# A change to a kernel

A Trainium2 kernel in Tile for eight cores. Each change is traced through the code before it is run; then its result is given, and at the end why.

## The inputs

From the reference program:

~~~python
kernel_name = 'mk_hybrid_d1_jaxref_r4_cbfbf7'
_drawn_inputs = setup_float32
def setup_float32(seed: int=0):
    np.random.seed(seed)
    _w = jnp.asarray
    def _L0_attn_a_setup():
        import jax, jax.numpy as jnp
        import numpy as np
        D_MODEL = 256
        N_HEAD = 16
        SEQ = 512
        BATCH = 2
        key = jax.random.key(0)
        x = jax.random.normal(key, (BATCH, SEQ, D_MODEL), dtype=jnp.float32)
        return {'x': x}
    _L0_attn_a_in = _L0_attn_a_setup()
    def _L0_attn_b_setup():
        import jax, jax.numpy as jnp
        import numpy as np
        B, S, D = (4, 512, 256)
        GAMMA = 1.0
        key = jax.random.key(0)
        ks = jax.random.split(key, 9)
        scale = 1.0 / np.sqrt(D)
        return {'x': jax.random.normal(ks[0], (B, S, D), dtype=jnp.float32), 'Wq': jax.random.normal(ks[1], (D, D), dtype=jnp.float32) * scale, 'bq': jax.random.normal(ks[2], (D,), dtype=jnp.float32) * 0.01, 'Wk': jax.random.normal(ks[3], (D, D), dtype=jnp.float32) * scale, 'bk': jax.random.normal(ks[4], (D,), dtype=jnp.float32) * 0.01, 'Wv': jax.random.normal(ks[5], (D, D), dtype=jnp.float32) * scale, 'bv': jax.random.normal(ks[6], (D,), dtype=jnp.float32) * 0.01, 'Wo': jax.random.normal(ks[7], (D, D), dtype=jnp.float32) * scale, 'bo': jax.random.normal(ks[8], (D,), dtype=jnp.float32) * 0.01}
    _L0_attn_b_in = _L0_attn_b_setup()
    def _L0_ffn_setup():
        import jax, jax.numpy as jnp
        import numpy as np
        B, T, D, F_FF, E, K = (8, 512, 256, 1024, 8, 2)
        key = jax.random.key(0)
        ks = jax.random.split(key, 6)
        s = 1.0 / np.sqrt(D)
        return {'x': jax.random.normal(ks[0], (B, T, D), jnp.float32), 'Wr': jax.random.normal(ks[1], (D, E), jnp.float32) * s, 'W1': jax.random.normal(ks[2], (E, D, F_FF), jnp.float32) * s, 'b1': jax.random.normal(ks[3], (E, F_FF), jnp.float32) * 0.01, 'W2': jax.random.normal(ks[4], (E, F_FF, D), jnp.float32) * (1.0 / np.sqrt(F_FF)), 'b2': jax.random.normal(ks[5], (E, D), jnp.float32) * 0.01}
    _L0_ffn_in = _L0_ffn_setup()
    _d = {'L0_attn_a_x': _L0_attn_a_in['x'], 'L0_attn_b_Wq': _L0_attn_b_in['Wq'], 'L0_attn_b_bq': _L0_attn_b_in['bq'], 'L0_attn_b_Wk': _L0_attn_b_in['Wk'], 'L0_attn_b_bk': _L0_attn_b_in['bk'], 'L0_attn_b_Wv': _L0_attn_b_in['Wv'], 'L0_attn_b_bv': _L0_attn_b_in['bv'], 'L0_attn_b_Wo': _L0_attn_b_in['Wo'], 'L0_attn_b_bo': _L0_attn_b_in['bo'], 'L0_ffn_Wr': _L0_ffn_in['Wr'], 'L0_ffn_W1': _L0_ffn_in['W1'], 'L0_ffn_b1': _L0_ffn_in['b1'], 'L0_ffn_W2': _L0_ffn_in['W2'], 'L0_ffn_b2': _L0_ffn_in['b2']}
    _x0 = _d['L0_attn_a_x']
    _d['L0_attn_a_x'] = jax.random.normal(jax.random.fold_in(jax.random.key(0), 1), (2, 2048, 256), dtype=_x0.dtype)
    del _x0
    return _d
def setup_float32(seed=0):
    import zlib
    import numpy as np
    out = dict(_drawn_inputs(seed))
    spreads = {}
    factors = {'L0_attn_b_bv': 7.633, 'L0_attn_b_bo': 8.0, 'L0_ffn_b1': 8.0, 'L0_ffn_b2': 6.736}
    for name, (base, spread) in spreads.items():
        noise = np.random.default_rng([zlib.crc32(name.encode()), seed]).standard_normal(out[name].shape)
        drawn = base * np.exp(spread * noise) if base else spread * noise
        out[name] = jnp.asarray(drawn.astype(out[name].dtype))
    for name, factor in factors.items():
        out[name] = (out[name] * factor).astype(out[name].dtype)
    return out
def setup_inputs():
    return {k: jnp.asarray(v).astype(jnp.bfloat16) for k, v in setup_float32(0).items()}
~~~

## The kernel

This version passes the check below. Parts that the changes do not touch are left out, as marked.

~~~python
from contextlib import ExitStack
import concourse.bass as bass
import concourse.tile as tile
from concourse import mybir
from concourse.libnrt import CoreAddress, get_dma_mask_from_physical, logical_to_physical_core_id
from concourse.masks import make_identity
F32 = mybir.dt.float32
BF = mybir.dt.bfloat16
U32 = mybir.dt.uint32
AF = mybir.ActivationFunctionType
ALU = mybir.AluOpType
AX = mybir.AxisListType
ET = mybir.EngineType
P = 128
EPS = 1e-5
GROUPS = [list(range(8))]
def input_shard_spec():
    return {"L0_attn_a_x": ("core_a", None, None)}
def peer(arm, rank):
    phys = logical_to_physical_core_id(arm.logical - arm.logical % 8 + rank, arm.node_id_4)
    ca = CoreAddress.from_physical(phys)
    return ca, get_dma_mask_from_physical(int(arm) % 128, phys)
def kernel(tc, ins, outs):
    nc = tc.nc
    with tc.tile_pool(name="const", bufs=1) as cp, tc.tile_pool(name="work", bufs=2) as wp, tc.tile_pool(
        name="psum", bufs=2, space=bass.MemoryType.PSUM
    ) as pp, tc.manual_schedule(engines={ET.PE, ET.DVE, ET.Activation, ET.Pool, ET.SP}):
        body(tc, nc, ins, outs[0], cp, wp, pp)
def body(tc, nc, ins, out, cp, wp, pp):
    x_in = ins["L0_attn_a_x"]
    def big():
        return pp.tile([P, 2, 512], F32, name="big", tag="big", bufs=2)
    def sm(shape, dtype=F32, name="sm"):
        return pp.tile(shape, dtype, name=name, tag="sm", bufs=2)
    def accb(shape, dtype=F32, name="acc"):
        return pp.tile(shape, dtype, name=name, tag="acc", bufs=2)
    xb = cp.tile([P, 16, 256], BF, name="xb")
# ... lines 38 to 43 left out
    xo = [cp.tile([P, 2, 256], BF, name=f"xo{i}") for i in range(2)]
# ... lines 45 to 52 left out
    def xq(q):
        return xo[q // 2][:, q % 2, :]
    wq = cp.tile([P, 2, 256], BF, name="wq")
    wk = cp.tile([P, 2, 256], BF, name="wk")
    wv = cp.tile([P, 2, 256], BF, name="wv")
    wo = cp.tile([P, 2, 256], BF, name="wo")
    for t_, n_ in ((wq, "Wq"), (wk, "Wk"), (wv, "Wv"), (wo, "Wo")):
        nc.sync.dma_start(out=t_[:], in_=ins["L0_attn_b_" + n_].rearrange("(k p) n -> p k n", p=P))
    brow = cp.tile([1, 3, 256], BF, name="brow")
    for i_, n_ in enumerate(("bq", "bk", "bo")):
        nc.sync.dma_start(out=brow[:, i_, :], in_=ins["L0_attn_b_" + n_].rearrange("(o n) -> o n", o=1))
    bvT = cp.tile([P, 2], BF, name="bvT")
    bdT = cp.tile([P, 4], BF, name="bdT")
    with nc.allow_non_contiguous_dma(reason="256-element bias vectors onto partitions"):
        nc.sync.dma_start(out=bvT[:], in_=ins["L0_attn_b_bv"].rearrange("(k p) -> p k", p=P))
        nc.sync.dma_start(out=bdT[:, 0:2], in_=ins["L0_attn_b_bq"].rearrange("(k p) -> p k", p=P))
        nc.sync.dma_start(out=bdT[:, 2:4], in_=ins["L0_attn_b_bk"].rearrange("(k p) -> p k", p=P))
    wr = cp.tile([P, 2, 8], BF, name="wr")
    nc.sync.dma_start(out=wr[:], in_=ins["L0_ffn_Wr"].rearrange("(k p) e -> p k e", p=P))
    b1r = cp.tile([64, P], BF, name="b1r")
    nc.sync.dma_start(out=b1r[:], in_=ins["L0_ffn_b1"].rearrange("e (f p) -> (e f) p", p=P))
    b2r = cp.tile([8, 256], BF, name="b2r")
    nc.sync.dma_start(out=b2r[:], in_=ins["L0_ffn_b2"][:, :])
    W1 = cp.tile([P, 8 * 2048], BF, name="W1")
    W2 = cp.tile([P, 8 * 2048], BF, name="W2")
# ... lines 78 to 86 left out
    epst = cp.tile([P, 1], F32, name="epst")
    nc.gpsimd.memset(epst[:], EPS)
    ident = cp.tile([P, P], BF, name="ident")
    make_identity(nc, ident[:])
    hm = cp.tile([P, 8], F32, name="hm")
# ... lines 92 to 98 left out
    allmask = cp.tile([P, 4, 32], BF, name="allmask")
# ... lines 100 to 104 left out
    zeros = cp.tile([P, 272], BF, name="zeros")
    nc.gpsimd.memset(zeros[:], 0.0)
    V = [cp.tile([P, 16, 17], BF, name=f"V{k}") for k in range(16)]
    for k in range(16):
        nc.gpsimd.memset(V[k][:, :, 16:17], 1.0)
    PZ = {off: cp.tile([P, 8, 128], BF, name=f"PZ{off}") for off in (32, 64, 96)}
    mhalf = cp.tile([P, 4], F32, name="mhalf")
    nc.gpsimd.memset(mhalf[:], -0.5)
    mask = cp.tile([P, 32], BF, name="mask")
    rlA = cp.tile([P, 2, 4, 8], F32, name="rlA")
    rlC = cp.tile([P, 4], F32, name="rlC")
    def ln_stats(src, nm, bufs, act=False):
        n = len(src)
        st = wp.tile([P, n, 6], F32, name="st" + nm, tag="st" + nm, bufs=bufs)
        mv = wp.tile([P, n, 2], F32, name="mv" + nm, tag="mv" + nm, bufs=bufs)
        for i, s in enumerate(src):
            nc.vector.bn_stats(out=st[:, i, :], in_=s)
            nc.vector.bn_aggr(out=mv[:, i, :], in_=st[:, i, :])
        rs = wp.tile([P, n], F32, name="rs" + nm, tag="rs" + nm, bufs=bufs)
        if act:
            nc.scalar.activation(out=rs[:], in_=mv[:, :, 1], func=AF.Ln, bias=epst[:], scale=1.0)
            nc.scalar.activation(out=rs[:], in_=rs[:], func=AF.Exp, scale=-0.5)
        else:
            nc.gpsimd.tensor_scalar(out=rs[:], in0=mv[:, :, 1], scalar1=EPS, scalar2=None, op0=ALU.add)
            nc.gpsimd.tensor_tensor(out=rs[:], in0=rs[:], in1=mhalf[:, 0:n], op=ALU.pow)
        return mv, rs
    def normalize(dst, src, mv, rs, i=0):
        nc.vector.tensor_scalar(
            out=dst, in0=src, scalar1=mv[:, i, 0:1], scalar2=rs[:, i : i + 1], op0=ALU.subtract, op1=ALU.mult
        )
    def transposes(xn, alloc=sm):
        pt = alloc([P, 2, P], BF, "trp")
        for t in range(2):
            nc.tensor.transpose(pt[:, t, :], xn[:, t * P : (t + 1) * P], ident[:])
        return pt
    def own_norm(src, mv, rs, nm):
        xn = wp.tile([P, 256], BF, name=nm, tag="xno", bufs=4)
        normalize(xn[:], src, mv, rs)
        return xn
    qT = cp.tile([P, 2, 512], BF, name="qT")
    Qm = cp.tile([P, 2, 8, 512], BF, name="Qm", tag="hT")
    KT = cp.tile([P, 16, 2, P], BF, name="KT", tag="W2s")
    x1 = cp.tile([P, 4, 256], F32, name="x1", tag="x1")
    xn1 = [None] * 4
    xnTb = cp.tile([P, 2, 512], BF, name="xnTb", tag="xnT")
    keep = {}
    def prep_stats(k, act=False):
        keep[k] = ln_stats([xb[:, k, :]], "k", 6, act)
    def prep_norm(k):
        mv, rs = keep[k]
        xn = wp.tile([P, 256], BF, name="xnk", tag="xnk", bufs=4)
        normalize(xn[:], xb[:, k, :], mv, rs)
        nc.gpsimd.tensor_copy(V[k][:, :, 0:16], xn[:].rearrange("p (h d) -> p h d", h=16))
        keep[k] = xn
    def prep_T(k):
        keep[k] = transposes(keep[k])
    def prep_evac(k):
        nc.vector.tensor_copy(KT[:, k, :, :], keep.pop(k)[:])
    def prep(k):
        prep_stats(k)
        yield
        yield
        yield
        prep_norm(k)
        yield
        prep_T(k)
        yield
        prep_evac(k)
    def qmask(t, v, act=False, lo=0, hi=512):
        if act:
            nc.scalar.mul(Qm[:, t, v, lo:hi], qT[:, t, lo:hi], hm[:, v : v + 1])
        else:
            nc.vector.tensor_scalar(
                out=Qm[:, t, v, lo:hi], in0=qT[:, t, lo:hi], scalar1=hm[:, v : v + 1], scalar2=None, op0=ALU.mult
            )
# ... lines 180 to 187 left out
    def emit_S(c):
        t, k, h0, nh, lo, hi = c
        n = hi - lo
        hb = nh // 2
        S = big()
        for b in range(2):
            for i in range(hb):
                nc.tensor.matmul(
                    S[:, b, i * n : (i + 1) * n], lhsT=KT[:, k, t, :], rhs=Qm[:, t, h0 + b * hb + i, lo:hi],
                    start=(i == 0), stop=True, skip_group_check=True,
                )
        return S
    def new_PT(c):
        t, k, h0, nh, lo, hi = c
        off = lo % 128
        if off and nh == 8:
            return PZ[off]
        PT = wp.tile([P, nh, hi - lo + off], BF, name="PT", tag="PT", bufs=8)
        if off:
            nc.gpsimd.memset(PT[:, :, 0:off], 0.0)
        return PT
    def emit_exp(c, S, PT):
        t, k, h0, nh, lo, hi = c
# ... lines 211 to 213 left out
        nc.scalar.activation(
            out=PT[:, :, off : off + n].rearrange("p (b i) n -> p b i n", b=2),
            in_=S[:, :, 0 : hb * n].rearrange("p b (i n) -> p b i n", i=hb),
            func=AF.Exp, scale=0.25,
        )
        if lo == 32 * k:
            nc.vector.tensor_mul(
                PT[:, :, off : off + 32], PT[:, :, off : off + 32], mask[:].unsqueeze(1).to_broadcast([P, nh, 32])
            )
    def new_acc():
        acc = [accb([P, 2, 8, 17]) for _ in range(2)]
        for a in acc:
            nc.tensor.matmul(
                a[:].rearrange("p q h d -> p (q h d)"), lhsT=zeros[:, 0:P], rhs=zeros[:], start=True, stop=False,
                skip_group_check=True,
            )
        return acc
    def emit_AV(c, PT, acc):
        t, k, h0, nh, lo, hi = c
        q0 = lo // 128
        for i in range(nh):
            for q in range(q0, hi // 128):
                nc.tensor.matmul(
                    acc[q // 2][:, q % 2, h0 + i, :], lhsT=PT[:, i, (q - q0) * P : (q - q0 + 1) * P],
                    rhs=V[k][:, 8 * t + h0 + i, :], start=False, stop=False, skip_group_check=True,
                )
    def finalize(t, q, acc):
        rl = rlA[:, t, q, :]
        nc.vector.reciprocal(rl, acc[q // 2][:, q % 2, :, 16])
        av = wp.tile([P, 8, 16], F32, name="av", tag="av")
        nc.vector.tensor_mul(av[:], acc[q // 2][:, q % 2, :, 0:16], rl.unsqueeze(2).to_broadcast([P, 8, 16]))
        nc.vector.tensor_add(
            x1[:, q, t * P : (t + 1) * P], av[:].rearrange("p h d -> p (h d)"), xq(q)[:, t * P : (t + 1) * P]
        )
    prm = {}
    pieces = []
    def prm_const():
        identn = cp.tile([P, P], F32, name="identn")
        nc.gpsimd.tensor_scalar(out=identn[:], in0=ident[:], scalar1=-1.0, scalar2=None, op0=ALU.mult)
        onec = cp.tile([P, 1], BF, name="onec")
        nc.gpsimd.memset(onec[:], 1.0)
        onesf = cp.tile([1, P], F32, name="onesf")
        nc.gpsimd.memset(onesf[:], 1.0)
        onesb = cp.tile([1, P], BF, name="onesb")
        nc.gpsimd.memset(onesb[:], 1.0)
        iota8 = cp.tile([1, 8], F32, name="iota8")
        nc.gpsimd.iota(iota8[:], pattern=[[1, 8]], base=0, channel_multiplier=0, allow_small_or_imprecise_dtypes=True)
        wrf = cp.tile([P, 2, 8], F32, name="wrf")
        nc.gpsimd.tensor_copy(wrf[:], wr[:])
        own = [cp.tile([P, 258], F32, name=f"own{i}") for i in range(4)]
        for o in own:
            nc.gpsimd.memset(o[:, 256:257].bitcast(BF), 1.0)
        prm.update(identn=identn, onec=onec, onesf=onesf, onesb=onesb, iota8=iota8, wrf=wrf, own=own)
    def prm_b1():
        pt = sm([P, 64], BF, "trp")
        nc.tensor.transpose(pt[:], b1r[:], ident[0:64, 0:64])
        yield
        b1T = cp.tile([P, 64], F32, name="b1T")
        nc.vector.tensor_copy(b1T[:], pt[:])
        prm["b1T"] = b1T
    def prm_wT(nm, wt, k):
        if k == 0:
            prm[nm] = cp.tile([P, 2, 256], BF, name="wT" + nm)
        pt = transposes(wt[:, k, :])
        yield
        nc.vector.tensor_copy(prm[nm][:, :, k * P : (k + 1) * P], pt[:])
    def prm_prod(nm, l, r, m):
        if m == 0:
            prm[nm] = cp.tile([P, 2, 256], BF, name=nm)
        ps = sm([P, 256], F32, "mm")
        for k in range(2):
            nc.tensor.matmul(ps[:], lhsT=l()[:, k, m * P : (m + 1) * P], rhs=r()[:, k, :], start=(k == 0), stop=(k == 1))
        yield
        nc.vector.tensor_copy(prm[nm][:, m, :], ps[:])
    def prm_beta():
        betaT = cp.tile([P, 2], BF, name="betaT")
        nc.vector.tensor_tensor(out=betaT[:], in0=bdT[:, 0:2], in1=bdT[:, 2:4], op=ALU.subtract)
        brb = cp.tile([1, 256], BF, name="brb")
        nc.vector.tensor_tensor(out=brb[:], in0=brow[:, 0, :], in1=brow[:, 1, :], op=ALU.subtract)
        prm.update(betaT=betaT, brb=brb)
    def prm_bA():
        bA = cp.tile([P, 2], F32, name="bA")
        ps = sm([P, 2], F32, "mm")
        for m in range(2):
            for k in range(2):
                nc.tensor.matmul(
                    ps[:, m : m + 1], lhsT=prm["k"][:, k, m * P : (m + 1) * P], rhs=prm["betaT"][:, k : k + 1],
                    start=(k == 0), stop=(k == 1),
                )
        yield
        nc.vector.tensor_copy(bA[:], ps[:])
        prm["bA"] = bA
    def prm_bvo():
        bvo = cp.tile([1, 256], BF, name="bvo")
        ps = sm([1, 256], F32, "mm")
        for k in range(2):
            nc.tensor.matmul(ps[:], lhsT=bvT[:, k : k + 1], rhs=wo[:, k, :], start=(k == 0), stop=(k == 1))
        yield
        nc.vector.tensor_tensor(out=bvo[:], in0=ps[:], in1=brow[:, 2, :], op=ALU.add)
        prm["bvo"] = bvo
    def prm_bvob():
        ps = sm([P, 256], F32, "mm")
        nc.tensor.matmul(ps[:], lhsT=prm["onesb"][:], rhs=prm["bvo"][:], start=True, stop=True)
        yield
        bvob = cp.tile([P, 256], F32, name="bvob")
        nc.vector.tensor_copy(bvob[:], ps[:])
        prm["bvob"] = bvob
    pieces += [prm_const, prm_b1, prm_beta]
    for nm, wt in (("q", wq), ("k", wk), ("v", wv)):
# ... lines 323 to 327 left out
    pieces += [prm_bA, prm_bvo, prm_bvob]
    def stats_into(st, mv, i, src):
        nc.vector.bn_stats(out=st[:, i, :], in_=src)
        nc.vector.bn_aggr(out=mv[:, i, :], in_=st[:, i, :])
# ... lines 332 to 335 left out
    st_b = wp.tile([P, 2, 6], F32, name="stqq", tag="stqq", bufs=2)
    mv_b = wp.tile([P, 2, 2], F32, name="mvqq", tag="mvqq", bufs=2)
    rs_b = wp.tile([P, 2], F32, name="rsqq", tag="rsqq", bufs=2)
    qst.append((mv_b, rs_b))
    stats_into(st_b, mv_b, 0, xq(2))
    def q_norm(g, act):
        mv, rs = qst[g]
        pts = []
        for i in range(2):
            xn = wp.tile([P, 256], BF, name="xnk", tag="xnk", bufs=4)
# ... lines 346 to 376 left out
    def at(ci, fn, *a):
        todo.setdefault(ci, []).append((fn, a))
    def prep1():
        prep_norm(1)
        prep_T(1)
        prep_evac(1)
    def finish(t, q):
        finalize(t, q, accs[t])
        if t == 1:
            st = ln_stats([x1[:, q, :]], "o", 4)
            yield
            yield
            yield
            xn1[q] = own_norm(x1[:, q, :], *st, "xn1")
            yield
            pt = transposes(xn1[q])
            yield
            nc.vector.tensor_copy(xnTb[:, :, q * P : (q + 1) * P], pt[:])
# ... lines 395 to 402 left out
    LAG = 2
    for ci in range(len(chunks) + LAG):
# ... lines 405 to 409 left out
        if ci >= LAG:
# ... lines 411 to 414 left out
            if (h0 + nh == 8) and (k, hi) in ((3, 512), (7, 512), (11, 384), (15, 512)):
# ... lines 416 to 418 left out
                else:
                    at(ci if (t, q) == (1, 2) else ci + 1, finish, t, q)
        running = [g for g in running if next(g, 0) is None]
        for fn, a in todo.pop(ci, []):
            g = fn(*a)
            if g is not None and next(g, 0) is None:
                running.append(g)
    assert not running
    assert not todo, todo.keys()
    onec, onesf, onesb, own = prm["onec"], prm["onesf"], prm["onesb"], prm["own"]
    def warm(n):
        sp = big()
        for i in range(n):
            o = 1792 * (i % 9)
            nc.tensor.matmul(sp[:, i % 2, :], lhsT=zeros[:, 0:P], rhs=W1[:, o : o + 512], start=True, stop=True)
    def sums_ok(rl, n):
        cl = wp.tile([P, n], F32, name="cl", tag="cl")
        nc.vector.tensor_scalar(out=cl[:], in0=rl, scalar1=1e-30, scalar2=1e30, op0=ALU.max, op1=ALU.min)
        ok = wp.tile([P, n], BF, name="ok", tag="ok")
        nc.vector.tensor_tensor(out=ok[:], in0=cl[:], in1=rl, op=ALU.is_equal)
        return ok
    def col_max(m):
        mn = wp.tile([P, 4], F32, name="mn", tag="mn")
        for q in range(4):
            pt = sm([P, P], F32, "mT")
            nc.tensor.matmul(pt[:], lhsT=m[:, q * P : (q + 1) * P], rhs=prm["identn"][:], start=True, stop=True)
            nc.vector.tensor_reduce(out=mn[:, q : q + 1], in_=pt[:], axis=AX.X, op=ALU.min)
        return mn
    def wide(nm, dtype=F32):
        return wp.tile([P, 512], dtype, name=nm, tag="PT", bufs=8)
    def careful_a():
        negm = wp.tile([P, 4, P], F32, name="negm", tag="PT", bufs=8)
# ... lines 451 to 457 left out
        with tc.For_i(0, 16) as h:
# ... lines 459 to 464 left out
            for k in range(16):
                lo = 128 * (k // 4)
                ps = big()[:, 0, :]
                nc.tensor.matmul(ps[:, lo:512], lhsT=KT[:, k, :, :].rearrange("p t n -> p (t n)")[:, bass.ds(t * P, P)], rhs=qh[:, lo:512], start=True, stop=True)
                nc.vector.tensor_copy(s[:, lo:512], ps[:, lo:512])
# ... lines 470 to 472 left out
            mnb = wp.tile([P, 4], BF, name="mnb", tag="mnb")
            nc.vector.tensor_copy(mnb[:], mn[:])
            pr = sm([1, 512], F32, "pr")
            for q in range(4):
                nc.tensor.matmul(
# ... lines 478 to 480 left out
            row = wp.tile([1, 512], BF, name="row", tag="PT", bufs=8)
            nc.vector.tensor_copy(row[:], pr[:])
            acc = accb([P, 4, 17])
            nc.tensor.matmul(
                acc[:].rearrange("p q d -> p (q d)"), lhsT=zeros[:, 0:P], rhs=zeros[:, 0:68], start=True, stop=False,
                skip_group_check=True,
            )
            for k in range(16):
                lo = 128 * (k // 4)
                ps = big()[:, 0, :]
                nc.tensor.matmul(ps[:, lo:512], lhsT=KT[:, k, :, :].rearrange("p t n -> p (t n)")[:, bass.ds(t * P, P)], rhs=qh[:, lo:512], start=True, stop=False)
                nc.tensor.matmul(ps[:, lo:512], lhsT=onesb[:], rhs=row[:, lo:512], start=False, stop=True)
                s = wide("s")
                nc.vector.tensor_copy(s[:, lo:512], ps[:, lo:512])
                nc.vector.tensor_add(s[:, lo : lo + P], s[:, lo : lo + P], negm[:, k % 4, :])
                pe = wide("pe", BF)
                nc.scalar.activation(out=pe[:, lo:512], in_=s[:, lo:512], func=AF.Exp, scale=0.25)
                for q in range(k // 4, 4):
                    nc.tensor.matmul(
                        acc[:, q, :], lhsT=pe[:, q * P : (q + 1) * P], rhs=V[k][:].rearrange("p h d -> p (h d)")[:, bass.ds(h * 17, 17)], start=False,
                        stop=False, skip_group_check=True,
                    )
            for q in range(4):
                rl = wp.tile([P, 1], F32, name="rl1", tag="rl1")
                nc.vector.reciprocal(rl[:], acc[:, q, 16:17])
                nc.vector.scalar_tensor_tensor(
                    out=x1[:, q, bass.ds(h * 16, 16)], in0=acc[:, q, 0:16], scalar=rl[:],
                    in1=xq(q)[:, bass.ds(h * 16, 16)], op0=ALU.mult, op1=ALU.add,
                )
    def ffn_route(xn, last, xs, xnT, lab, alloc, ok, n, careful):
        lmine = cp.tile([1, 8], F32, name="lmine" + lab)
        lall = cp.tile([1, 8, 8], F32, name="lall" + lab)
        stack = ExitStack()
        cc = stack.enter_context(tc.collective(replica_groups=GROUPS, shared_outs=[lall[:]], sems=1))
        cc.wait_entry_barrier(synchronizes=[])
        def new_u():
            u = alloc([P, 3], F32, "u")
            nc.tensor.matmul(u[:], lhsT=zeros[:, 0:P], rhs=zeros[:, 0:3], start=True, stop=False, skip_group_check=True)
            return u
        def add_xn(u, i):
            for k in range(2):
                nc.tensor.matmul(
                    u[:, k : k + 1], lhsT=xn[i][:, k * P : (k + 1) * P], rhs=onec[:], start=False, stop=False,
                    skip_group_check=True,
                )
        def add_raw(u, i):
            mv, rs = last[i]
            for k in range(2):
                nc.tensor.matmul(
                    u[:, k : k + 1], lhsT=xs[:, i, k * P : (k + 1) * P], rhs=rs[:], start=False, stop=False,
                    skip_group_check=True,
                )
            nc.tensor.matmul(
                u[:, 2:3], lhsT=mv[:, 0, 0:1].to_broadcast([P, P]), rhs=rs[:], start=False, stop=False,
                skip_group_check=True,
            )
        def logits(u):
            us = wp.tile([P, 2], F32, name="us", tag="us")
            nc.vector.tensor_scalar(out=us[:], in0=u[:, 0:2], scalar1=u[:, 2:3], scalar2=None, op0=ALU.subtract)
            lp = alloc([1, 8], F32, "lp")
            for k in range(2):
                nc.tensor.matmul(lp[:], lhsT=us[:, k : k + 1], rhs=prm["wrf"][:, k, :], start=(k == 0), stop=(k == 1))
            nc.vector.tensor_copy(lmine[:], lp[:])
        def to_xnT(i):
            pt = transposes(xn[i], alloc)
            nc.vector.tensor_copy(xnT[:, :, i * P : (i + 1) * P], pt[:])
        ps = pp.tile([1, n], F32, name="okn", tag="big", bufs=2)
        nc.tensor.matmul(ps[:], lhsT=onec[:], rhs=ok[:], start=True, stop=True)
        cnt = wp.tile([1, 1], U32, name="cnt", tag="cnt")
        with nc.allow_low_precision(reason="a count of at most 8192 is exact"):
            nc.vector.tensor_reduce(out=cnt[:], in_=ps[:], axis=AX.X, op=ALU.add)
        u = new_u()
        for i in range(4):
            if i not in last:
                add_xn(u, i)
        for i in last:
            add_raw(u, i)
        logits(u)
        for i in last:
            xn[i] = own_norm(xs[:, i, :], *last[i], "xn" + lab)
        fit = nc.values_load(
            cnt[0:1, 0:1], engines=(ET.PE, ET.DVE, ET.Activation, ET.Pool, ET.SP), min_val=0, max_val=P * n
        )
        with tc.If(fit < P * n):
            careful()
            u = new_u()
            for i in range(4):
                mv, rs = ln_stats([xs[:, i, :]], "o", 4)
                normalize(xn[i][:], xs[:, i, :], mv, rs)
                add_xn(u, i)
            logits(u)
            for i in range(4):
                if i not in last:
                    to_xnT(i)
            nc.scalar.preload_act_table_set("gelu_and_others")
        (recv,) = cc.sems
        inc = cc.remote_dma_broadcast_einops(lall[:], lmine[:], remote_sem=recv, repeat="R p f -> S p R f")
        cc.wait_inc(recv, inc, acquire=[lall[:]])
        stack.close()
        for i in last:
            to_xnT(i)
        warm(9)
        lg = wp.tile([1, 8], F32, name="lg", tag="lg")
        nc.vector.tensor_reduce(
            out=lg[:], in_=lall[:, bass.ds(bidx * 4, 4), :].rearrange("p r e -> p e r"), axis=AX.X, op=ALU.add
        )
        tv = wp.tile([1, 8], F32, name="tv", tag="tv")
        ti = wp.tile([1, 8], U32, name="ti", tag="ti")
        nc.vector.max(out=tv[:], in_=lg[:])
        nc.vector.max_index(out=ti[:], in_max=tv[:], in_values=lg[:])
        return tv, ti
    def ffn(route, xs, xnT, lab, out_tile):
        tv, ti = route
        def expert(i):
            ereg.append(nc.values_load(ti[0:1, i : i + 1], engines=(ET.PE, ET.DVE), min_val=0, max_val=7))
        ereg = []
        expert(0)
        b1s = wp.tile([P, 2, 8], F32, name="b1s", tag="b1s")
        nc.vector.tensor_copy(b1s[:, 0, :], prm["b1T"][:, bass.ds(ereg[0] * 8, 8)])
        df = wp.tile([1, 2], F32, name="df", tag="df")
        nc.vector.tensor_tensor(out=df[:, 0:1], in0=tv[:, 1:2], in1=tv[:, 0:1], op=ALU.subtract)
        nc.scalar.activation(out=df[:, 1:2], in_=df[:, 0:1], func=AF.Tanh, scale=0.5 / 2048.0)
        tif = wp.tile([1, 2], F32, name="tif", tag="tif")
        nc.vector.tensor_copy(tif[:], ti[:, 0:2])
        wts = wp.tile([1, 2], F32, name="wts", tag="wts")
# ... lines 606 to 609 left out
        gt = wp.tile([1, 2, 8], F32, name="gt", tag="gt")
        for i in range(2):
            nc.vector.tensor_scalar(
                out=gt[:, i, :], in0=prm["iota8"][:], scalar1=tif[:, i : i + 1], scalar2=wts[:, i : i + 1],
                op0=ALU.is_equal, op1=ALU.mult,
            )
        gate = wp.tile([1, 8], F32, name="gate", tag="gate")
        nc.vector.tensor_add(gate[:], gt[:, 0, :], gt[:, 1, :])
        W2s = cp.tile([P, 2, 8, 256], BF, name="W2s" + lab, tag="W2s")
        hT = cp.tile([P, 2, 8, 512], BF, name="hT" + lab, tag="hT")
        gT = wp.tile([8, P], BF, name="gT", tag="gT")
        def w1(e, f2):
            hp = big()
            for j in range(2):
                f = 2 * f2 + j
                for k in range(2):
                    nc.tensor.matmul(
                        hp[:, j, :], lhsT=W1[:, bass.ds(ereg[e] * 2048 + (k * 1024 + f * P), P)], rhs=xnT[:, k, :],
                        start=(k == 0), stop=(k == 1),
                    )
            for j in range(2):
                f = 2 * f2 + j
                nc.scalar.activation(
                    out=hT[:, e, f, :], in_=hp[:, j, :], func=AF.Gelu, bias=b1s[:, e, f : f + 1], scale=1.0
                )
        ys = {}
        def y_part(i, e, f0=0, f1=8):
            if i not in ys:
                ys[i] = accb([P, 256], F32, "yp")
                nc.tensor.matmul(ys[i][:], lhsT=gT[:], rhs=b2r[:], start=True, stop=False)
            for f in range(f0, f1):
                nc.tensor.matmul(
                    ys[i][:], lhsT=hT[:, e, f, i * P : (i + 1) * P], rhs=W2s[:, e, f, :], start=False,
                    stop=(e == 1 and f == 7),
                )
            if e == 1 and f1 == 8:
                out_tile(i, ys[i])
        for f2 in range(2):
            w1(0, f2)
        expert(1)
        nc.vector.tensor_copy(b1s[:, 1, :], prm["b1T"][:, bass.ds(ereg[1] * 8, 8)])
        gp = sm([8, P], F32, "gp")
        nc.tensor.matmul(gp[:], lhsT=gate[:], rhs=onesf[:], start=True, stop=True)
        nc.vector.tensor_copy(gT[:], gp[:])
        wpz = sm([P, 2], F32, "wpz")
        nc.tensor.matmul(wpz[:], lhsT=onesf[:], rhs=wts[:], start=True, stop=True)
        wc = wp.tile([P, 2], F32, name="wc", tag="wc")
# ... lines 657 to 660 left out
                scalar1=wc[:, e : e + 1], scalar2=None, op0=ALU.mult,
            )
        for f2 in range(2, 4):
            w1(0, f2)
        for f2 in range(4):
            w1(1, f2)
            y_part(f2 // 2, 0, 4 * (f2 % 2), 4 * (f2 % 2) + 4)
        return y_part
    warm(6)
    last = {3: ln_stats([x1[:, 3, :]], "o", 4, True)}
    nc.scalar.preload_act_table_set("gelu_and_others")
    ok = sums_ok(rlA[:].rearrange("p t q v -> p (t q v)"), 64)
    route = ffn_route(xn1, last, x1, xnTb, "1", sm, ok, 64, careful_a)
    x2 = cp.tile([P, 4, 256], F32, name="x2")
    x2b = cp.tile([P, 4, 256], F32, name="x2b")
    AqT = cp.tile([P, 2, 512], BF, name="AqT")
    cqb = cp.tile([P, 512], F32, name="cqb")
    rcv = [cp.tile([P, 3, 258], F32, name=f"rcv{i}", tag=f"rcv{i}") for i in range(4)]
    stats2 = {}
    xn2 = [None] * 4
    def out_b(i, yp):
        nc.vector.tensor_add(x2[:, i, :], yp[:], x1[:, i, :])
        stats2[i] = ln_stats([x2[:, i, :]], "o", 4, i == 3)
    ypart = ffn(route, x1, xnTb, "b", out_b)
    nc.scalar.preload_act_table_set("natural_log_exp_and_others")
    stack = ExitStack()
    xc = stack.enter_context(tc.collective(replica_groups=GROUPS, shared_outs=[r[:] for r in rcv], sems=4, stream="keys"))
    def send_keys(i):
        for arm in tc.SwitchCoreId(engines=[ET.Pool], n=128):
            r = arm.logical % 8
            dsts = []
            for d in range(1, 4):
                ca, m = peer(arm, r - r % 4 + (r % 4 + d) % 4)
                dsts.append(bass.Dst(rcv[i][:, d - 1, :], rid=ca.rid, pnc=ca.pnc, write_sem=xc.sems[i].sem))
            xc.remote_dma_fused([bass.RemoteDMATransfer(dma_engine_mask=m, src=own[i][:], dsts=dsts)])
        xc.wait_inc(xc.sems[i], 48, acquire=[rcv[i][:]])
    def norm2(i):
        xn2[i] = own_norm(x2[:, i, :], *stats2[i], "xn2")
    def trans2(i):
        pt = transposes(xn2[i])
        nc.vector.tensor_copy(own[i][:, 0:128].bitcast(BF).rearrange("p (t n) -> p t n", t=2), pt[:])
    HALF = 0.5**0.5
    cqs = {}
    def own_rest(i):
        xT = own[i][:, 0:128].bitcast(BF).rearrange("p (t n) -> p t n", t=2)
        R = big()
        kv = R[:, 0, :].rearrange("p (j n) -> p j n", j=2)
        for j, w_ in enumerate((prm["Wvo"], wk)):
            for k in range(2):
                nc.tensor.matmul(kv[:, j, :], lhsT=xT[:, k, :], rhs=w_[:, k, :], start=(k == 0), stop=(k == 1))
        qp = R[:, 1, 0:256]
        nc.tensor.matmul(qp, lhsT=onesb[:], rhs=prm["brb"][:], start=True, stop=False)
        for k in range(2):
            nc.tensor.matmul(qp, lhsT=xT[:, k, :], rhs=wq[:, k, :], start=False, stop=(k == 1))
        aq = sm([P, 2, P], F32, "aq")
        for m in range(2):
            for k in range(2):
                nc.tensor.matmul(
                    aq[:, m, :], lhsT=prm["M"][:, k, m * P : (m + 1) * P], rhs=xT[:, k, :], start=(k == 0), stop=(k == 1)
                )
        nc.scalar.copy(own[i][:, 128:256].bitcast(BF), kv[:, 0, :])
        sq = wp.tile([P, 256], BF, name="sq", tag="sq", bufs=2)
        nc.scalar.activation(out=sq[:], in_=kv[:, 1, :], func=AF.Square, scale=HALF, accum_out=own[i][:, 257:258])
        cqs[i] = wp.tile([P, 1], F32, name="cqh", tag="cqh", bufs=4)
        sq = wp.tile([P, 256], BF, name="sq", tag="sq", bufs=2)
        nc.scalar.activation(out=sq[:], in_=qp, func=AF.Square, scale=HALF, accum_out=cqs[i][:])
        nc.vector.tensor_tensor(
            out=AqT[:, :, i * P : (i + 1) * P], in0=aq[:], in1=prm["bA"][:].unsqueeze(2).to_broadcast([P, 2, P]),
            op=ALU.add,
        )
    def own_cq(i):
        cqp = sm([P, P], F32, "cqp")
        nc.tensor.matmul(cqp[:], lhsT=cqs[i][:].to_broadcast([P, P]), rhs=prm["identn"][:], start=True, stop=True)
        nc.vector.tensor_copy(cqb[:, i * P : (i + 1) * P], cqp[:])
    keys = [own[0], own[1], own[2]]
    kap = [o[:] for o in keys]
    for i in range(3):
        kap += [rcv[i][:, j, :] for j in range(3)]
    kap += [own[3][:]] + [rcv[3][:, j, :] for j in range(3)]
    groups = [(h, 4 * g) for h in range(2) for g in range(4)]
    def c_S(gi):
        c_bias(gi, c_dots(gi))
    def c_dots(gi):
        h, k0 = groups[gi]
        S = pp.tile([P, 4, 256], F32, name="Sc", tag="big", bufs=2)
        for j in range(4):
            ap = kap[k0 + j]
            for m in range(2):
                nc.tensor.matmul(
                    S[:, j, :], lhsT=ap[:, m * 64 : (m + 1) * 64].bitcast(BF), rhs=AqT[:, m, 256 * h : 256 * h + 256],
                    start=(m == 0), stop=(m == 1), skip_group_check=True,
                )
        return S
    def c_bias(gi, S):
        h, k0 = groups[gi]
        dsx[gi] = d = wp.tile([P, 4, 256], F32, name="dsx", tag="dsx", bufs=3)
        for j in range(4):
            nc.vector.scalar_tensor_tensor(
                out=d[:, j, :], in0=S[:, j, :], scalar=kap[k0 + j][:, 257:258],
                in1=cqb[:, 256 * h : 256 * h + 256], op0=ALU.subtract, op1=ALU.add,
            )
    def c_exp(dsx):
        nc.scalar.activation(out=dsx[:], in_=dsx[:], func=AF.Exp, scale=2.0)
        pc = wp.tile([P, 4, 256], BF, name="pc", tag="PT", bufs=8)
        nc.scalar.activation(out=pc[:], in_=dsx[:], func=AF.Exp)
        return pc
    uacc = {}
    dsx = {}
    def c_AV(gi, pc):
        h, k0 = groups[gi]
        if k0 == 0:
            for q in range(2):
                uacc[2 * h + q] = (accb, sm)[h]([P, 257], F32, "uacc")
        for q in range(2):
            for j in range(4):
                nc.tensor.matmul(
                    uacc[2 * h + q][:], lhsT=pc[:, j, q * P : (q + 1) * P], rhs=kap[k0 + j][:, 128:257].bitcast(BF)[:, 0:257],
                    start=(k0 + j == 0), stop=(k0 + j == 15),
                )
    x3 = cp.tile([P, 4, 256], F32, name="x3", tag="x1")
    xn3 = [None] * 4
    xnTd = cp.tile([P, 2, 512], BF, name="xnTd", tag="xnT")
    def c_fin(q):
        rl = rlC[:, q : q + 1]
        nc.vector.reciprocal(rl, uacc[q][:, 256:257])
        nc.vector.scalar_tensor_tensor(
            out=x3[:, q, :], in0=uacc[q][:, 0:256], scalar=rl, in1=x2b[:, q, :], op0=ALU.mult, op1=ALU.add
        )
    def careful_c():
        def scores(ap):
            ps = big()[:, 0, :]
            for m_ in range(2):
                nc.tensor.matmul(
                    ps, lhsT=ap[:, m_ * 64 : (m_ + 1) * 64].bitcast(BF), rhs=AqT[:, m_, :], start=(m_ == 0), stop=(m_ == 1)
                )
            d = wide("d")
            nc.vector.scalar_tensor_tensor(
                out=d[:], in0=ps, scalar=ap[:, 257:258], in1=cqb[:], op0=ALU.subtract, op1=ALU.add
            )
            nc.scalar.activation(out=d[:], in_=d[:], func=AF.Exp, scale=2.0)
            return d
        m = wide("m")
        nc.vector.memset(m[:], 0.0)
        for ap in kap:
            nc.vector.tensor_tensor(out=m[:], in0=m[:], in1=scores(ap)[:], op=ALU.max)
        mn = col_max(m)
        pb = big()[:, 0, :]
        for q in range(4):
            nc.tensor.matmul(
                pb[:, q * P : (q + 1) * P], lhsT=mn[:, q : q + 1].to_broadcast([P, P]), rhs=prm["identn"][:], start=True,
                stop=True, skip_group_check=True,
            )
        mb = wide("mb")
        nc.vector.tensor_copy(mb[:], pb)
        for q in range(4):
            uacc[q] = (accb, sm)[q // 2]([P, 257], F32, "uacc")
        for i, ap in enumerate(kap):
            d = scores(ap)
            nc.vector.tensor_tensor(out=d[:], in0=d[:], in1=mb[:], op=ALU.subtract)
            pe = wide("pe", BF)
            nc.scalar.activation(out=pe[:], in_=d[:], func=AF.Exp)
            for q in range(4):
                nc.tensor.matmul(
# ... lines 824 to 826 left out
        for q in range(4):
            c_fin(q)
    def x2_bias(i):
        nc.gpsimd.tensor_tensor(out=x2b[:, i, :], in0=x2[:, i, :], in1=prm["bvob"][:], op=ALU.add)
    ypart(0, 1)
    ypart(1, 1)
    ypart(2, 0)
    norm2(0)
    ypart(2, 1)
    norm2(1)
    trans2(0)
    ypart(3, 0)
    own_rest(0)
    send_keys(0)
    trans2(1)
    ypart(3, 1, 0, 4)
    norm2(2)
    own_rest(1)
    trans2(2)
    send_keys(1)
    ypart(3, 1, 4, 8)
    own_rest(2)
    send_keys(2)
    own_cq(0)
    own_cq(1)
    norm2(3)
    S = c_dots(0)
    trans2(3)
    c_bias(0, S)
    own_rest(3)
    send_keys(3)
    stack.close()
    for i in range(4):
        x2_bias(i)
    c_S(1)
    own_cq(2)
    own_cq(3)
    for gi in range(8):
        pc = c_exp(dsx.pop(gi))
        if gi + 2 < 8:
            c_S(gi + 2)
        if gi == 7:
            xn3[0] = own_norm(x3[:, 0, :], *keep["d", 0], "xn3")
            pt = transposes(xn3[0], accb)
            nc.vector.tensor_copy(xnTd[:, :, 0:P], pt[:])
            xn3[1] = own_norm(x3[:, 1, :], *keep["d", 1], "xn3")
        c_AV(gi, pc)
        if gi in (3, 4):
            c_fin(gi - 3)
        if gi in (5, 6):
            keep["d", gi - 5] = ln_stats([x3[:, gi - 5, :]], "o", 4)
    pt = transposes(xn3[1], accb)
    nc.vector.tensor_copy(xnTd[:, :, P : 2 * P], pt[:])
    warm(3)
    last = {}
    for q in range(2, 4):
        c_fin(q)
        last[q] = ln_stats([x3[:, q, :]], "o", 4, True)
    nc.scalar.preload_act_table_set("gelu_and_others")
    route = ffn_route(xn3, last, x3, xnTd, "3", accb, sums_ok(rlC[:], 4), 4, careful_c)
    oq = [cp.tile([P, 8, 256], BF, name=f"oq{i}", tag=f"rcv{i}") for i in range(4)]
    for i in range(4):
        nc.gpsimd.memset(oq[i][:, 1:8, :], 0.0)
    ov = out.rearrange("b (q p c) d -> q p b c d", q=4, p=P, c=4)
    stack = ExitStack()
    oc = stack.enter_context(tc.collective(replica_groups=GROUPS, shared_outs=[o[:] for o in oq], sems=4, stream="out"))
    def out_d(i, yp):
        nc.vector.tensor_add(oq[i][:, 0, :], yp[:], x3[:, i, :])
        for arm in tc.SwitchCoreId(engines=[ET.Pool], n=128):
            r = arm.logical % 8
            if r:
# ... lines 898 to 901 left out
                )
            else:
                if i == 0:
                    oc.wait_entry_barrier(synchronizes=[])
# ... lines 906 to 908 left out
        nc.scalar.dma_start(out=ov[i, :, 1, :, :], in_=oq[i][:, 4:8, :])
    ypart = ffn(route, x3, xnTd, "d", out_d)
    ypart(0, 1)
    ypart(1, 1)
    for i in range(2, 4):
        for e in range(2):
            ypart(i, e)
    stack.close()
~~~

## The check

Each version is built for the chip and then run in the instruction-level simulator with its race detector on. The run must end, and the outputs must be finite and agree with the reference within bounds. A version can fail by a data race, a semaphore race, a deadlock, NaN or inf, wrong values, a read of memory that it has not written, or a refusal by the build. The simulator fills memory that was never written with NaN and refuses most reads of bytes that still belong to an earlier tile. Tile gives a tile its slot at its first write; tiles of one tag take their slots in the order in which the code first writes them, while other ready work may be reordered; a deadlock over slots is found when the kernel is built.

## Change 1, to the kernel above

~~~diff
--- before.py
+++ after.py
@@ -128,6 +128,20 @@
             nc.gpsimd.tensor_scalar(out=rs[:], in0=mv[:, :, 1], scalar1=EPS, scalar2=None, op0=ALU.add)
             nc.gpsimd.tensor_tensor(out=rs[:], in0=rs[:], in1=mhalf[:, 0:n], op=ALU.pow)
         return mv, rs
+    def raw_stats(x, nm):
+        xr = wp.tile([P, 256], BF, name="xr", tag="xr" + nm, bufs=2)
+        nc.scalar.copy(xr[:], x)
+        st = wp.tile([P, 1, 6], F32, name="st" + nm, tag="st" + nm, bufs=4)
+        mv = wp.tile([P, 1, 2], F32, name="mv" + nm, tag="mv" + nm, bufs=4)
+        nc.vector.bn_stats(out=st[:, 0, :], in_=x)
+        nc.vector.bn_aggr(out=mv[:, 0, :], in_=st[:, 0, :])
+        rs = wp.tile([P, 1], F32, name="rs" + nm, tag="rs" + nm, bufs=4)
+        rr = wp.tile([P, 2], BF, name="rr", tag="rr" + nm, bufs=2)
+        nc.vector.tensor_copy(rr[:, 0:1], mv[:, 0, 0:1])
+        nc.scalar.activation(out=rs[:], in_=mv[:, :, 1], func=AF.Ln, bias=epst[:], scale=1.0)
+        nc.scalar.activation(out=rr[:, 1:2], in_=rs[:], func=AF.Exp, scale=-0.5)
+        nc.scalar.activation(out=rs[:], in_=rs[:], func=AF.Exp, scale=-0.5)
+        return mv, rs, xr, rr
     def normalize(dst, src, mv, rs, i=0):
         nc.vector.tensor_scalar(
             out=dst, in0=src, scalar1=mv[:, i, 0:1], scalar2=rs[:, i : i + 1], op0=ALU.subtract, op1=ALU.mult
@@ -507,7 +521,7 @@
                     out=x1[:, q, bass.ds(h * 16, 16)], in0=acc[:, q, 0:16], scalar=rl[:],
                     in1=xq(q)[:, bass.ds(h * 16, 16)], op0=ALU.mult, op1=ALU.add,
                 )
-    def ffn_route(xn, last, xs, xnT, lab, alloc, ok, n, careful):
+    def ffn_route(xn, last, late, xs, xnT, lab, alloc, ok, n, careful):
         lmine = cp.tile([1, 8], F32, name="lmine" + lab)
         lall = cp.tile([1, 8, 8], F32, name="lall" + lab)
         stack = ExitStack()
@@ -524,14 +538,14 @@
                     skip_group_check=True,
                 )
         def add_raw(u, i):
-            mv, rs = last[i]
+            xr, rr = last[i][2:]
             for k in range(2):
                 nc.tensor.matmul(
-                    u[:, k : k + 1], lhsT=xs[:, i, k * P : (k + 1) * P], rhs=rs[:], start=False, stop=False,
+                    u[:, k : k + 1], lhsT=xr[:, k * P : (k + 1) * P], rhs=rr[:, 1:2], start=False, stop=False,
                     skip_group_check=True,
                 )
             nc.tensor.matmul(
-                u[:, 2:3], lhsT=mv[:, 0, 0:1].to_broadcast([P, P]), rhs=rs[:], start=False, stop=False,
+                u[:, 2:3], lhsT=rr[:, 0:1].to_broadcast([P, P]), rhs=rr[:, 1:2], start=False, stop=False,
                 skip_group_check=True,
             )
         def logits(u):
@@ -557,7 +571,7 @@
             add_raw(u, i)
         logits(u)
         for i in last:
-            xn[i] = own_norm(xs[:, i, :], *last[i], "xn" + lab)
+            xn[i] = own_norm(xs[:, i, :], *last[i][0:2], "xn" + lab)
         fit = nc.values_load(
             cnt[0:1, 0:1], engines=(ET.PE, ET.DVE, ET.Activation, ET.Pool, ET.SP), min_val=0, max_val=P * n
         )
@@ -570,14 +584,14 @@
                 add_xn(u, i)
             logits(u)
             for i in range(4):
-                if i not in last:
+                if i not in late:
                     to_xnT(i)
             nc.scalar.preload_act_table_set("gelu_and_others")
         (recv,) = cc.sems
         inc = cc.remote_dma_broadcast_einops(lall[:], lmine[:], remote_sem=recv, repeat="R p f -> S p R f")
         cc.wait_inc(recv, inc, acquire=[lall[:]])
         stack.close()
-        for i in last:
+        for i in late:
             to_xnT(i)
         warm(9)
         lg = wp.tile([1, 8], F32, name="lg", tag="lg")
@@ -667,10 +681,10 @@
             y_part(f2 // 2, 0, 4 * (f2 % 2), 4 * (f2 % 2) + 4)
         return y_part
     warm(6)
-    last = {3: ln_stats([x1[:, 3, :]], "o", 4, True)}
+    last = {3: raw_stats(x1[:, 3, :], "o")}
     nc.scalar.preload_act_table_set("gelu_and_others")
     ok = sums_ok(rlA[:].rearrange("p t q v -> p (t q v)"), 64)
-    route = ffn_route(xn1, last, x1, xnTb, "1", sm, ok, 64, careful_a)
+    route = ffn_route(xn1, last, (3,), x1, xnTb, "1", sm, ok, 64, careful_a)
     x2 = cp.tile([P, 4, 256], F32, name="x2")
     x2b = cp.tile([P, 4, 256], F32, name="x2b")
     AqT = cp.tile([P, 2, 512], BF, name="AqT")
@@ -701,42 +715,52 @@
         nc.vector.tensor_copy(own[i][:, 0:128].bitcast(BF).rearrange("p (t n) -> p t n", t=2), pt[:])
     HALF = 0.5**0.5
     cqs = {}
-    def own_rest(i):
+    def own_dots(i):
         xT = own[i][:, 0:128].bitcast(BF).rearrange("p (t n) -> p t n", t=2)
-        R = big()
-        kv = R[:, 0, :].rearrange("p (j n) -> p j n", j=2)
+        if i < 2:
+            R = big()
+            kv, qa = R[:, 0, :], R[:, 1, :]
+        else:
+            kv, qa = sm([P, 512], F32, "kv")[:], sm([P, 512], F32, "qa")[:]
+        kv = kv.rearrange("p (j n) -> p j n", j=2)
         for j, w_ in enumerate((prm["Wvo"], wk)):
             for k in range(2):
                 nc.tensor.matmul(kv[:, j, :], lhsT=xT[:, k, :], rhs=w_[:, k, :], start=(k == 0), stop=(k == 1))
-        qp = R[:, 1, 0:256]
+        qp = qa[:, 0:256]
         nc.tensor.matmul(qp, lhsT=onesb[:], rhs=prm["brb"][:], start=True, stop=False)
         for k in range(2):
             nc.tensor.matmul(qp, lhsT=xT[:, k, :], rhs=wq[:, k, :], start=False, stop=(k == 1))
-        aq = sm([P, 2, P], F32, "aq")
+        aq = qa[:, 256:512].rearrange("p (m n) -> p m n", m=2)
         for m in range(2):
             for k in range(2):
                 nc.tensor.matmul(
                     aq[:, m, :], lhsT=prm["M"][:, k, m * P : (m + 1) * P], rhs=xT[:, k, :], start=(k == 0), stop=(k == 1)
                 )
+        return kv, qp, aq
+    def own_keys(i, kv, qp, aq):
         nc.scalar.copy(own[i][:, 128:256].bitcast(BF), kv[:, 0, :])
         sq = wp.tile([P, 256], BF, name="sq", tag="sq", bufs=2)
         nc.scalar.activation(out=sq[:], in_=kv[:, 1, :], func=AF.Square, scale=HALF, accum_out=own[i][:, 257:258])
         cqs[i] = wp.tile([P, 1], F32, name="cqh", tag="cqh", bufs=4)
         sq = wp.tile([P, 256], BF, name="sq", tag="sq", bufs=2)
         nc.scalar.activation(out=sq[:], in_=qp, func=AF.Square, scale=HALF, accum_out=cqs[i][:])
+        send_keys(i)
+    def own_aq(i, kv, qp, aq):
         nc.vector.tensor_tensor(
-            out=AqT[:, :, i * P : (i + 1) * P], in0=aq[:], in1=prm["bA"][:].unsqueeze(2).to_broadcast([P, 2, P]),
+            out=AqT[:, :, i * P : (i + 1) * P], in0=aq, in1=prm["bA"][:].unsqueeze(2).to_broadcast([P, 2, P]),
             op=ALU.add,
         )
+    def own_rest(i):
+        h = own_dots(i)
+        own_keys(i, *h)
+        own_aq(i, *h)
     def own_cq(i):
         cqp = sm([P, P], F32, "cqp")
         nc.tensor.matmul(cqp[:], lhsT=cqs[i][:].to_broadcast([P, P]), rhs=prm["identn"][:], start=True, stop=True)
         nc.vector.tensor_copy(cqb[:, i * P : (i + 1) * P], cqp[:])
-    keys = [own[0], own[1], own[2]]
-    kap = [o[:] for o in keys]
-    for i in range(3):
-        kap += [rcv[i][:, j, :] for j in range(3)]
-    kap += [own[3][:]] + [rcv[3][:, j, :] for j in range(3)]
+    kap = [own[0][:], own[1][:], rcv[0][:, 0, :], rcv[0][:, 1, :], rcv[0][:, 2, :]] + [rcv[1][:, j, :] for j in range(3)]
+    for i in range(2, 4):
+        kap += [own[i][:]] + [rcv[i][:, j, :] for j in range(3)]
     groups = [(h, 4 * g) for h in range(2) for g in range(4)]
     def c_S(gi):
         c_bias(gi, c_dots(gi))
@@ -837,34 +861,37 @@
     trans2(0)
     ypart(3, 0)
     own_rest(0)
-    send_keys(0)
     trans2(1)
     ypart(3, 1, 0, 4)
     norm2(2)
     own_rest(1)
     trans2(2)
-    send_keys(1)
+    own_cq(0)
     ypart(3, 1, 4, 8)
-    own_rest(2)
-    send_keys(2)
-    own_cq(0)
     own_cq(1)
+    S = c_dots(0)
+    h2 = own_dots(2)
+    c_bias(0, S)
+    own_keys(2, *h2)
     norm2(3)
-    S = c_dots(0)
+    S = c_dots(1)
+    own_aq(2, *h2)
     trans2(3)
-    c_bias(0, S)
-    own_rest(3)
-    send_keys(3)
-    stack.close()
-    for i in range(4):
-        x2_bias(i)
-    c_S(1)
-    own_cq(2)
-    own_cq(3)
+    c_bias(1, S)
+    h3 = own_dots(3)
     for gi in range(8):
         pc = c_exp(dsx.pop(gi))
+        if gi == 0:
+            own_keys(3, *h3)
+            own_aq(3, *h3)
+            stack.close()
+            for i in range(4):
+                x2_bias(i)
         if gi + 2 < 8:
             c_S(gi + 2)
+        if gi == 1:
+            own_cq(2)
+            own_cq(3)
         if gi == 7:
             xn3[0] = own_norm(x3[:, 0, :], *keep["d", 0], "xn3")
             pt = transposes(xn3[0], accb)
@@ -875,15 +902,13 @@
             c_fin(gi - 3)
         if gi in (5, 6):
             keep["d", gi - 5] = ln_stats([x3[:, gi - 5, :]], "o", 4)
-    pt = transposes(xn3[1], accb)
-    nc.vector.tensor_copy(xnTd[:, :, P : 2 * P], pt[:])
-    warm(3)
+    warm(8)
     last = {}
     for q in range(2, 4):
         c_fin(q)
-        last[q] = ln_stats([x3[:, q, :]], "o", 4, True)
+        last[q] = raw_stats(x3[:, q, :], "o")
     nc.scalar.preload_act_table_set("gelu_and_others")
-    route = ffn_route(xn3, last, x3, xnTd, "3", accb, sums_ok(rlC[:], 4), 4, careful_c)
+    route = ffn_route(xn3, last, (1, 2, 3), x3, xnTd, "3", accb, sums_ok(rlC[:], 4), 4, careful_c)
     oq = [cp.tile([P, 8, 256], BF, name=f"oq{i}", tag=f"rcv{i}") for i in range(4)]
     for i in range(4):
         nc.gpsimd.memset(oq[i][:, 1:8, :], 0.0)
~~~

### Trace

1. The hunks, in order.
   - Hunk 1 adds `raw_stats`: new tags `xro` (512 B, 2 slots) and `rro` (4 B of data, 2 slots). It reuses `sto`, `mvo` and `rso` with the `[P,1,...]` shapes of `ln_stats`.
   - Hunk 2 gives `ffn_route` a `late` argument.
   - Hunk 3 makes the `add_raw` operands bf16.
   - Hunk 4 slices `last[i][0:2]` for `own_norm`.
   - Hunk 5 selects the transposes by `late`, inside and after the `If`.
   - Hunk 6 changes the phase 1 call.
   - Hunk 7 splits `own_rest` into `own_dots`, `own_keys` (which now sends) and `own_aq`. It moves `aq` into `qp`'s bank, puts `kv`/`qa` for i=2,3 in tag `sm`, and reorders `kap`.
   - Hunk 8 reorders the key exchange against score groups 0 and 1.
   - Hunk 9 drops the early transpose of `xn3[1]`, makes `warm(3)` into `warm(8)` and uses `raw_stats`.

2. `raw_stats`: who writes each byte before its first read? `xr` is written whole by `nc.scalar.copy(xr[:], x)`. `rr[:, 0:1]` comes from VectorE and `rr[:, 1:2]` from the first Exp. `rs` holds the Ln result when that Exp reads it, and is then overwritten in place by the same engine's second Exp. The ranges in `rr` are disjoint, and Tile supplies the semaphores. All operands are SBUF on ScalarE or VectorE, and a bf16 column at a 2-byte offset is element aligned. Nothing is left unwritten.

3. Slots of the "o" tags (4 each). In phase 1 one `raw_stats` tuple is released by `own_norm` in `ffn_route`. `stats2` then takes four, released by `norm2(0..3)`. Later `keep["d",0]`, `keep["d",1]` and two `raw_stats` make four, and the first two are freed by the `own_norm` calls at gi=7. Phase 3 needs two `xr` and two `rr`, with two slots each; phase 1's pair is finished after `add_raw`. No slot is waited on by its own holder.

4. `add_raw` matmuls: `lhsT=xr[:, ...]` and `rhs=rr[:, 1:2]` are both bf16, so the dtypes match, and the output is `u` in fp32 PSUM. `new_u` opens with start=True over all three columns, so every later start=False accumulates. The broadcast-mean matmul contracts mean times rs over the tokens, as before. Does the rounding move the router? Tokens from `add_xn` are already summed as bf16 normalised values. Here x, the mean and rs each carry about 2^-9 relative rounding, independent per token, and the same rounded rs multiplies x and the mean. Summed over the tokens that is far below a typical gap between logits; only a near tie between experts could flip.

5. `late`, phase 1: `(3,)` equals the keys of `last`, so behaviour is unchanged. Phase 3: `last` is {2,3} and `late` is (1,2,3). `xn3[0]` is transposed at gi=7. `xn3[1]` is normalised there, read by `add_xn`, and transposed after the `If`. If the careful branch runs, it rewrites all four `xn` tiles, transposes only i=0, and leaves 1..3 to the common tail. Each 128-column block of `xnTd` therefore has a current writer on both paths. Tag `xno` has 4 slots and four tiles are live.

6. `own_dots` banks. For i<2, `R` has `kv` in its first bank, and `qp` (0:256) and `aq` (256:512) in its second. The `qp` group ends with `stop=(k == 1)` before `aq[:,0,:]` starts. The Trainium skill's PSUM page says `first_mm` clears bits and not data, so finished `qp` values survive; each `aq` half finishes before the next one starts.
   New risk: ScalarE squares `qp` while VectorE adds on `aq` in one bank, which that page calls a collision even for reads. Both are views of one tile (`R`, or `qa`), and Tile's bank tracker serialises a same-bank pair of engines within a tensor. `own_keys` precedes `own_aq` in the code, so VectorE waits for ScalarE, and ScalarE never waits for that add. The question closes there.

7. Slots of `sm` (2), in write order: pt(0), pt(1), pt(2), cqp(0), cqp(1), kv2, qa2, pt(3), kv3, qa3, cqp(2), cqp(3), uacc[2], uacc[3].
   - kv2/qa2 need the cqp copies, issued earlier on VectorE.
   - pt(3) needs kv2, freed by `own_keys(2, *h2)` on ScalarE, issued before.
   - kv3 and qa3 need qa2 (freed by `own_aq(2)`) and pt(3) (freed by its copy), both before `own_dots(3)`.
   - cqp(2)/cqp(3) at gi=1 need `own_keys(3)` and `own_aq(3)`, issued at gi=0.
   - uacc[2]/uacc[3] at gi=4 need only the cqp copies.
   A `[P,512]` F32 tile is 2048 B, exactly one bank. No cycle.

8. Slots of `big` (2): R0, R1, S0, S1, S2 and so on. S0 needs R0 freed by `own_keys(0)`/`own_aq(0)`, and S1 needs R1. S2, from `c_S(2)` at gi=0, needs `c_bias(0)`, long issued. `acc`: uacc[0]/uacc[1] follow `out_b(2)` and `out_b(3)`. The pt at gi=7 follows `c_fin(0)`, issued at gi=3 (`c_fin(1)` at gi=4). In phase 3, u, lp and three pt tiles rotate, each evacuated by VectorE before the next need. `dsx` has 3 buffers; at gi=0 entry 0 is popped, 1 is live and 2 is written.

9. `kap` by hand: group 0 is own0, own1, rcv0[0], rcv0[1]; group 1 is rcv0[2], rcv1[0..2]; group 2 is own2, rcv2; group 3 is own3, rcv3. That is sixteen entries, each once. Scores, bias column 257 and values all index the same entry, so the sum is only permuted; start falls at 0 and stop at 15. `AqT` 0:256 is written by `own_aq(0)` and `own_aq(1)`, and `cqb` 0:256 by `own_cq(0)` and `own_cq(1)`, before `c_dots(0)`/`c_bias(0)`. The second half is first used by `c_S(4)` at gi=2, after `own_aq(3)` at gi=0 and `own_cq(3)` at gi=1.

10. Does receiving inside the open collective race or hang across cores? `send_keys(i)` ends with `xc.wait_inc(xc.sems[i], 48, acquire=[rcv[i][:]])`, three peers times 16, one semaphore per tile. `c_dots(0)` follows send 0 and send 1 in the code, and `c_dots(1)` likewise, so each read of rcv0 or rcv1 is after its acquire. The version before the change also read `rcv[0][:,0,:]` in group 0 before `stack.close()`. PE waits for rcv0 before `own_dots(2)`, so send 2 depends on peers' send 0; send 3 depends on peers' sends 0 and 1. Sends 0 and 1 need no receipt of a later index, so the chain goes strictly upward and ends. ScalarE runs `c_exp` of group 0 before `own_keys(3)`, which again needs only rcv0.

11. `send_keys` inside `own_keys` reads all 258 columns of `own[i]`: 0:128 from `trans2`, 128:256 from the ScalarE copy, 256 from the `prm_const` memset, 257 from `accum_out`. All four precede it. `x2_bias` at gi=0 precedes `c_fin(0)` at gi=3. `warm(8)` tops out at column 1792*7+512 = 13056 of 16384. SBUF grows by little over 1 KiB; the total cannot be formed with lines left out.

12. Weighing: no fault was found that is certain on any schedule. The riskiest new access is the `qp`/`aq` shared bank read by two engines, closed by both being views of one tile with `own_keys` before `own_aq`. Next is the early read of rcv1, closed by `acquire=[rcv[i][:]]`. What remains is a router near tie or the unseen SBUF total. The forecast is that the version passes.

Verdict before the run: it passes the check (chance of passing: 82 in 100).

### Result

The version was refused by the build.

~~~text
ValueError: Not enough space for pool "work" with 38.6875 kb per partition, max_allocated=0 in MemoryType.SB. There was 38.15625 kb per partition left
Pool allocated at kernel.py:34
~~~

## Trying a fix

The message says that pool "work" needs 38.6875 kb per partition and 38.15625 kb is left: 0.53125 kb, or 544 bytes, too much. The change adds no const tile. In work, `raw_stats` adds two tags, each with two slots. `xro` holds 256 bf16 values, 512 bytes, so 1024 bytes. `rro` holds 4 bytes, padded to 32, so 64 bytes. Without these 1088 bytes the pool would need 37.625 kb and fit. The line with `tag="xr" + nm` sets the refusal off. A repair has to free at least 544 bytes without losing `xr`. Tag `sq` has the same shape, dtype and `bufs=2`, and its tiles only take the unread main output of the Square calls, between the two uses of `raw_stats`. Sharing it frees 1024 bytes and keeps both late copies of x3.

~~~diff
--- before.py
+++ after.py
@@ -130,5 +130,5 @@
         return mv, rs
     def raw_stats(x, nm):
-        xr = wp.tile([P, 256], BF, name="xr", tag="xr" + nm, bufs=2)
+        xr = wp.tile([P, 256], BF, name="xr", tag="sq", bufs=2)
         nc.scalar.copy(xr[:], x)
         st = wp.tile([P, 1, 6], F32, name="st" + nm, tag="st" + nm, bufs=4)
~~~

The pool should need 37.6875 kb of 38.15625 kb, leaving 480 bytes. The first `xr` is last read by `add_raw` before any `sq` is written. The eight `sq` tiles have no reader, so for their slots the two phase 3 copies wait only for earlier ScalarE writes, and two slots hold both. No wait cycle appears. The refusal came before any run, so a hidden fault in the reordered key exchange or a router near tie remains the main risk. Chance of passing: 83 in 100.

The patched version passed the check.

The run confirms that the pools now fit and that the reordered exchange, the shared banks and the router's rounding pass together. None of those hunks was tested alone, and the patched version was not run on a chip. The patch cures the fault and gives up only two private slots: `xr` now rotates with the Square outputs, behind writes of the same engine.

## Why change 1 failed

The deciding rule is that a pool whose tiles are placed without `offset=` asks for the padded size of each tag times its buffers, summed whether or not the tiles are live together; it comes from the message and the code. Before the change only the pool's spare room protected these lines. The reused "o" tags for `st`, `mv` and `rs` added nothing, because their shapes and four buffers were already there. No program exists, so nothing could reach a chip.

The trace in hindsight. Step 11 went wrong: "SBUF grows by little over 1 KiB; the total cannot be formed with lines left out." The growth was right. That the room exceeded it was assumed.

The work pool can be added up from printed tags. `PT` takes 16384 bytes, `dsx` 12288, `xno` and `xnk` 2048 each, `av` and `sq` 1024 each. With the small tags at 32-byte padding the sum before the change is 38528 bytes; after it, 39616.

The printed const tiles, counting three transposed weights and two products, come to 173760 bytes. The Trainium skill's SBUF page gives about 208 KiB usable per partition, or 212992 bytes. At most 39232 remain, already fewer than 39616. Step 1 had even listed both new tags with their slots.

Step 12 then put the unseen total last among the risks. The checks of banks, slots and receives reached no fault, and the patched version keeps those lines.

To carry over. When a change adds a tag to a pool in a kernel whose SBUF is nearly full, add up padded tile size times buffers for every printed tag and compare it with the room left, even if the growth is only about 1 KiB.
